# A change to a kernel

A Trainium2 kernel in raw Bass. Each change is traced through the code before it is run; then its result is given, and at the end why.

## The inputs

The reference program's inputs, by name, type and shape:

~~~text
L0_attn_hidden_states: float32 [1, 1024, 256]
L0_attn_q_proj_w: float32 [3072, 256]
L0_attn_kv_a_proj_w: float32 [128, 256]
L0_attn_kv_a_ln_w: float32 [64]
L0_attn_kv_b_proj_w: float32 [4096, 64]
L0_attn_o_proj_w: float32 [256, 2048]
L0_ffn_router_weight: float32 [64, 256]
L0_ffn_gate_up_proj: float32 [64, 256, 192]
L0_ffn_down_proj: float32 [64, 96, 256]
L1_attn_w_f: float32 [256, 256]
L1_attn_w_i: float32 [256, 256]
L1_attn_w_v: float32 [256, 256]
L1_attn_w_q: float32 [256, 256]
L1_attn_w_ro: float32 [256, 256]
L1_attn_w_aux: float32 [256, 256]
L1_attn_w_up: float32 [256, 256]
L1_attn_w_gate: float32 [256, 256]
L1_attn_w_down: float32 [256, 256]
L1_attn_init_state: float32 [256]
L1_ffn_router_w: float32 [256, 8]
L1_ffn_w1: float32 [8, 256, 1024]
L1_ffn_w2: float32 [8, 512, 256]
L1_ffn_w_gate: float32 [256, 1024]
L1_ffn_w_up: float32 [256, 1024]
L1_ffn_w_down: float32 [1024, 256]
~~~

## The kernel

This version passes the check below. Parts that the changes do not touch are left out, as marked.

~~~python
import concourse.bass as bass
from concourse import mybir
from contextlib import ExitStack
P = 128
T, HID = 1024, 256
TILES = T // P
HC = HID // P
HEADS, NOPE, ROPE, VDIM, RANK = 16, 128, 64, 128, 64
QDIM = NOPE + ROPE
PAIRS = HEADS // 2
LN_EPS, RMS_EPS = 1e-5, 1e-6
BANK = 512
MASKED = -1e30
E0, TOP0, CAP, I0 = 64, 8, 128, 96
SLOTS = E0 * CAP
ROW = HID + 2 * TOP0
E1, TOP1, I1, SH = 8, 2, 512, 1024
# ... lines 18 to 23 left out
BLOCKS = T * TOP1 // P + E1 - 1
# ... lines 25 to 27 left out
def build(nc, x, xT, wq, wq_ropeT, wkv_aT, kv_ln, wkv_b, woT, router0T, gate_up0, down0, w_in, init_state,
# ... lines 29 to 33 left out
    with ctx:
        def sb(name, shape, dt=f32):
            return ctx.enter_context(nc.sbuf_tensor(name, shape, dt))
        def sem(name):
            return ctx.enter_context(nc.semaphore(name))
# ... lines 39 to 58 left out
        ident = sb("ident", [P, P])
# ... lines 60 to 91 left out
        pT_hi = [xT_hi[:, 0, 0:BANK], xT_hi[:, 0, BANK:], xT_lo[:, 1, 0:BANK]]
        pT_lo = [xT_lo[:, 0, 0:BANK], xT_lo[:, 0, BANK:], xT_lo[:, 1, BANK:]]
# ... lines 94 to 96 left out
        sgd = sb("sgd", [P, 2, BANK])
# ... lines 98 to 104 left out
        x1 = x1_rows[:, :, 0:HID]
        homes, top_f = x1_rows[:, :, HID:HID + TOP0], x1_rows[:, :, HID + TOP0:]
# ... lines 107 to 109 left out
        earlier = sb("earlier", [P, P], bf16)
        ones_bf = sb("ones_bf", [P, P], bf16)
        iota_e = sb("iota_e", [P, E0])
        spare = cutB4(TILES, TOP0)
# ... lines 114 to 116 left out
        top_v = cutB4(TILES, TOP0)
        top_i = sb("top_i", [P, TILES, TOP0], u32)
# ... lines 119 to 121 left out
        onehot = wkb.rearrange("p h r -> p (h r)")[:, 0:TOP0 * E0].rearrange("p (a b) -> p a b", a=TOP0)
        placed = wkb.rearrange("p h r -> p (h r)")[:, TOP0 * E0:].rearrange("p (a b) -> p a b", a=TOP0)
        place8 = cutB4(TILES, TOP0)
        valid = sb("valid", [P, TILES, TOP0])
        slot = cutB4(TILES, TOP0)
        slot_t = sb("slot_t", [P, TOP0])
        RING = 8
        send_i = sb("send_i", [P, TILES, TOP0], i32)
        home_i = sb("home_i", [P, RING], i32)
        weight = sb("weight", [P, TILES, TOP0])
# ... lines 132 to 140 left out
        mine = area3[:, 7168 + E0:7168 + E0 + 4 * TOP0].rearrange("p (a e k) -> p a e k", a=2, e=2)
        home = area3[:, 7168 + 2 * E0:7168 + 2 * E0 + 2]
        gathered = cutC2(2, TOP0, HID)
# ... lines 144 to 155 left out
        x3T = cutD3(HC, T)
        SC = SH // P
# ... lines 158 to 162 left out
        hs = cutD3(SC, BANK)
# ... lines 164 to 166 left out
        hd, hdT = cutE3(BANK), cutE3(2, BANK)
        yd = hs[:, SC - 1, :].rearrange("p (u n) -> p u n", u=2)
        router1_s = sb("router1_s", [P, HC, E1])
        iota_b = sb("iota_b", [P, BLOCKS])
        iota_r = sb("iota_r", [P, TILES])
        lg1 = sb("lg1", [P, TILES, E1])
        tv1 = sb("tv1", [P, TILES, E1])
# ... lines 174 to 180 stand in the diff
        nblk = sb("nblk", [P, E1])
        ones_e = sb("ones_e", [P, E1])
        blk_end = sb("blk_end", [P, E1])
        blk_start = sb("blk_start", [P, E1])
        own_cmp = sb("own_cmp", [P, BLOCKS, E1])
        owner = sb("owner", [P, BLOCKS])
        owner_i = sb("owner_i", [P, BLOCKS], i32)
# ... lines 188 to 193 left out
        xe_d = nc.dram_tensor("xe_d", (SLOTS + T * TOP0, ROW), f32).ap()
        ye_d = nc.dram_tensor("ye_d", (SLOTS + T * TOP0, HID), f32).ap()
        banks = [ctx.enter_context(nc.psum_tensor(f"scores{u}", [P, 2 * BANK], f32)) for u in range(2)]
        pT = [ctx.enter_context(nc.psum_tensor(f"probsT_ps{u}", [P, BANK], f32)) for u in range(2)]
        misc = ctx.enter_context(nc.psum_tensor("misc_ps", [P, BANK], f32))
        acc = ctx.enter_context(nc.psum_tensor("acc_ps", [P, BANK], f32))
        ctx_ps = misc
        def out_of(n):
            return (half[3] if n > LAST_TWO and n % 2 else acc)[:, 0:HID]
        half = [banks[u][:, b * BANK:(b + 1) * BANK] for u in range(2) for b in range(2)]
        ld_x, ld_xT, ld_kv = (sem(n) for n in ("ld_x", "ld_xT", "ld_kv"))
        ld_head = [sem(f"ld_head{u}") for u in range(2)]
        consts, made = sem("consts"), sem("made")
        x_split, kv_ready, sq_done, keys_done, kT_ps, k_split, lat_split = (
            sem(n) for n in ("x_split", "kv_ready", "sq_done", "keys_done", "kT_ps", "k_split", "lat_split"))
        weff_ps, weff_f32, weff_split, wvo_ps, wvo_done, qT_ps, qT_done = (
            sem(n) for n in ("weff_ps", "weff_f32", "weff_split", "wvo_ps", "wvo_done", "qT_ps", "qT_done"))
        q_half, q_split, scores_ready, max_ready, probs_ready = (
            sem(n) for n in ("q_half", "q_split", "scores_ready", "max_ready", "probs_ready"))
        pT_ps, hi_done, lo_done, ctx_step, ctx_copied, rinv_done, out_ready, out_read = (
            sem(n) for n in ("pT_ps", "hi_done", "lo_done", "ctx_step", "ctx_copied", "rinv_done", "out_ready",
                             "out_read"))
        dve_w, dve_ln = sem("dve_w"), sem("dve_ln")
        dve_step, var_done, rstd_done, x1_done, stored = (
            sem(n) for n in ("dve_step", "var_done", "rstd_done", "x1_done", "stored"))
        block = ctx.enter_context(nc.Block())
        rows_zeroed, homes_made, home_step, home_done = (
            sem(n) for n in ("rows_zeroed", "homes_made", "home_step", "home_done"))
        zeroed, x1T_psd, x1T_done, logits_done, logits_read, chosen_done, place_done, place_read, send_done = (
# ... lines 223 to 228 stand in the diff
        ld_dn = [sem(f"ld_dn{u}") for u in range(RING // 2)]
        ld_xe = [sem(f"ld_xe{u}") for u in range(RING // 2)]
        moved = [sem(f"moved{u}") for u in range(RING)]
        xeT_ps, xeT_done, gu_ready, silu_done, h_done, ye_ps, ye_done = (
            sem(n) for n in ("xeT_ps", "xeT_done", "gu_ready", "silu_done", "h_done", "ye_ps", "ye_done"))
        (ld_wc, combined, comb_step, x2_done, x2T_psd, x2T_done, fi_ready, vq_ready,
         ug_ready, gates_done, mid_step, z_done, r_done, lu_done, mix_ready, mix_read, x3_done) = (
            sem(n) for n in ("ld_wc", "combined", "comb_step", "x2_done", "x2T_psd",
                             "x2T_done", "fi_ready", "vq_ready", "ug_ready", "gates_done", "mid_step", "z_done",
                             "r_done", "lu_done", "mix_ready", "mix_read", "x3_done"))
        gath = [sem(f"gath{u}") for u in range(2)]
        (ld_w1, ld_w2, ld_sh, ld_router1, x3T_ps, x3T_done, lg1_ready, d_step, ch1_done, pl1_ready, slots1_ready,
         sent1, tanh1, consts1, gs_ready, gs_silu, hs_done, sh_ready, sh_read, last_go) = (
            sem(n) for n in ("ld_w1", "ld_w2", "ld_sh", "ld_router1", "x3T_ps", "x3T_done", "lg1_ready", "d_step",
                             "ch1_done", "pl1_ready", "slots1_ready", "sent1", "tanh1", "consts1", "gs_ready",
                             "gs_silu", "hs_done", "sh_ready", "sh_read", "last_go"))
        ld_xd = [sem(f"ld_xd{u}") for u in range(2)]
        st_yd = [sem(f"st_yd{u}") for u in range(2)]
        (xdT_ps, xdT_half, xdT_done, w1_half, w1_split, w1_used, sgd_done, hd_done, hdT_ps, hdT_done, yd_ps, yd_done,
         final_step, result_done) = (
            sem(n) for n in ("xdT_ps", "xdT_half", "xdT_done", "w1_half", "w1_split", "w1_used", "sgd_done", "hd_done", "hdT_ps", "hdT_done", "yd_ps",
                             "yd_done", "final_step", "result_done"))
        st_out = [sem(f"st_out{u}") for u in range(2)]
        rec_ps = [[half[0], half[1], half[2]], [half[3], pT[0], pT[1]]]
        passed = sem("passed")
        root_done = sem("root_done")
        shw_half, shw_split, x3T_half, x3T_split = (sem(n) for n in ("shw_half", "shw_split", "x3T_half", "x3T_split"))
        x1_flat = x1_rows[:].rearrange("p t n -> p (t n)")
        def chain(eng, signal, base=0):
            count = [0]
            def link(ins):
                count[0] += 1
                ins.then_inc(signal, 1)
                eng.wait_ge(signal, base + count[0])
            return link
# ... lines 264 to 282 left out
        def w1_chunk(eng, i):
            e = eng.value_load(owner_i[0:1, bass.ds(i, 1)], min_val=0, max_val=E1 - 1)
# ... lines 285 to 288 left out
        def hold(eng, signal, value):
            eng.wait_ge(signal, value)
            eng.sem_inc(passed, 1)
# ... lines 292 to 321 left out
        def seat_of(what, n):
            return (pT + half[0:3])[seats[seat(what, n)]]
# ... lines 324 to 326 left out
        def row_of(n):
            if n < SHORT:
                return prob_rows[n % 20 // 2][:, n % 2 * BANK:(n % 2 + 1) * BANK]
# ... lines 330 to 336 left out
        def score_bank(n):
            if n < SHORT:
                return half[n % 4]
# ... lines 340 to 355 left out
        def _(sp):
# ... lines 357 to 412 left out
            sp.dma_start(init2[:], init_state).then_inc(ld_router1, 16)
            sp.dma_start(router1_s[:], router1.rearrange("(c p) e -> p c e", p=P)).then_inc(ld_router1, 16)
# ... lines 415 to 419 left out
            for u in range(2):
                sp.wait_ge(sent[u], 16 * TILES * TOP0 // 2)
# ... lines 422 to 427 left out
            homes_v = ye_d[SLOTS:, :].rearrange("(t p k) n -> t p (k n)", p=P, k=TOP0)
            def load_results(t):
                sp.dma_start(gathered[:, t % 2], homes_v[t].rearrange("p (k n) -> p k n", k=TOP0)).then_inc(gath[t % 2], 16)
            for u in range(RING):
                sp.wait_ge(moved[u], 16 * E0 // RING)
# ... lines 433 to 436 left out
            for t in range(TILES):
# ... lines 438 to 440 left out
                if t + 2 < E1:
                    load_w1(t + 2)
                if t >= TILES - 3:
                    dst, src = loads_sh[t - TILES + 3]
                    sp.dma_start(dst, src).then_inc(ld_sh, 16)
            sp.wait_ge(x3_done, TILES)
            for e in range(E1):
# ... lines 448 to 463 left out
        def _(pool):
            pool.memset(ident[:], 0.0).then_inc(made, 1)
# ... lines 466 to 468 left out
            pool.affine_select(out=ident[:], in_=ident[:], compare_op=ALU.not_equal, fill=1.0, base=0,
# ... lines 470 to 473 left out
            pool.tensor_copy(ident_bf[:], ident[:]).then_inc(consts, 1)
            pool.memset(zero_rows[:], 0.0).then_inc(consts0, 1)
            pool.memset(ones_bf[:], 1.0).then_inc(made, 1)
            pool.memset(earlier[:], 1.0).then_inc(made, 1)
            pool.memset(chosen_before[:, 0, :], 0.0).then_inc(made, 1)
            pool.wait_ge(made, 8)
            pool.affine_select(out=earlier[:], in_=earlier[:], compare_op=ALU.is_gt, fill=0.0, base=0,
# ... lines 481 to 483 left out
            pool.iota(spare, pattern=[[P, TILES], [T, TOP0]], base=SLOTS, channel_multiplier=1,
                      allow_small_or_imprecise_dtypes=True).then_inc(consts0, 1)
            pool.iota(iota_b[:], pattern=[[1, BLOCKS]], base=0, channel_multiplier=0,
                      allow_small_or_imprecise_dtypes=True).then_inc(consts1, 1)
            pool.iota(iota_r[:], pattern=[[P, TILES]], base=0, channel_multiplier=0,
                      allow_small_or_imprecise_dtypes=True).then_inc(consts1, 1)
            pool.memset(ones_e[:], 1.0).then_inc(consts1, 1)
            pool.memset(last_eps[:], LN_EPS).then_inc(consts1, 1)
            pool.iota(homes, pattern=[[P * TOP0, TILES], [1, TOP0]], base=SLOTS, channel_multiplier=TOP0,
                      allow_small_or_imprecise_dtypes=True).then_inc(homes_made, 1)
# ... lines 494 to 499 stand in the diff
                qt, h = divmod(2 * m, HEADS)
                two = qT[:, h * T:(h + 2) * T].rearrange("p (h t) -> p h t", h=2)[:, :, qt * P:(qt + 1) * P]
                if m >= 3:
                    pool.wait_ge(scores_ready, 2 * (m - 3) + 2)
                pool.tensor_copy(q_his[m % 3], two).then_inc(q_half, 1)
                pool.wait_ge(q_half, m + 1)
                pool.tensor_tensor(q_los[m % 3], two, q_his[m % 3].bitcast(f32), ALU.subtract).then_inc(q_split, 1)
# ... lines 507 to 509 left out
            def send(t, k):
                pool.wait_ge(send_done, t + 1)
                pool.indirect_dma_start(xe_d, bass.IndirectOffsetOnAxis(send_i[:, t, k:k + 1], 0),
                                        x1_rows[:, t, :], None).then_inc(sent[k % 2], 16)
# ... lines 514 to 518 left out
            def pool_slot(G, i, n):
# ... lines 520 to 522 left out
                if t == 0 and at == 0:
                    pool.wait_ge(homes_made, 2)
                    pool.wait_ge(rows_zeroed, 16 * ROWS_ZEROED)
                if 0 <= t < TILES - 1 and (t < TILES - 2 and at % 2 or t == TILES - 2 and at < TOP0):
                    send(t, at // 2 if t < TILES - 2 else at)
                if SETS + 2 <= G < GROUPS and (G % SETS, i) == (2, 0):
                    rstd_of(tile_of(G) - 1)
            head_slots(pool_slot)
# ... lines 531 to 536 stand in the diff
                pool.indirect_dma_start(ye_d, bass.IndirectOffsetOnAxis(home_i[:, u:u + 1], 0),
                                        ye[:, u, :], None).then_inc(moved[u], 16)
            pool.wait_ge(zeroed, 16 * ZEROINGS)
            for e in range(RING):
                send_home(e, e)
            with pool.Fori(1, E0 // RING) as i:
                for u in range(RING):
                    send_home(RING * i + u, u)
# ... lines 545 to 553 left out
            for t in range(TILES):
                for k in range(TOP1):
                    pool.indirect_dma_start(xd_d, bass.IndirectOffsetOnAxis(slot1[:, t, k:k + 1], 0),
                                            x1[:, t, :], None).then_inc(sent1, 16)
            pool.wait_ge(st_yd[0], 16 * (BLOCKS - BLOCKS // 2))
            pool.wait_ge(st_yd[1], 16 * (BLOCKS // 2))
            for t in range(TILES):
                for k in range(TOP1):
                    pool.indirect_dma_start(last_rows[:, t, k, :], None, yd_d,
                                            bass.IndirectOffsetOnAxis(slot1[:, t, k:k + 1], 0)).then_inc(moved[t], 16)
# ... lines 564 to 566 left out
        def _(act):
# ... lines 568 to 570 left out
            def weff_copy(h, u):
                act.wait_ge(weff_ps, h + 1)
                act.copy(weff[:, u, :, 0:RANK],
# ... lines 574 to 604 left out
            def copy_ctx(G):
# ... lines 606 to 608 left out
                act.copy(ctxT[:, G % 2, :], ctx_ps[:]).then_inc(ctx_copied, 1)
            def copy_x1T(t):
# ... lines 611 to 613 left out
                act.copy(x1T[:], seat_of("rows", t)[:, 0:HID].rearrange("p (c n) -> p c n", c=HC)).then_inc(x1T_done, 1)
# ... lines 615 to 630 left out
            def expert_act(e, u):
                b = u % 2
                act.wait_ge(gu_ready, e + 1)
                act.activation(sg[:, b, :], half[b][0:I0, 0:P], ACT.Silu).then_inc(silu_done, 1)
            def expert_out(e, u):
                act.wait_ge(ye_ps, e + 1)
                if past(e, RING):
                    act.wait_ge(moved[u], turn(e, u) - 16)
                act.copy(ye[:, u, :], half[2 + u % 2][:, 0:HID]).then_inc(ye_done, 1)
# ... lines 640 to 651 left out
            def copy_x2T(t, u):
                act.wait_ge(x2T_psd, t + 1)
                act.copy(x2T[:, u], x1T_ps_c).then_inc(x2T_done, 1)
# ... lines 655 to 669 left out
                act.wait_ge(ug_ready, t + 1)
                act.activation(lgate[:, u], of(c[:, n:]), ACT.Silu).then_inc(gates_done, 1)
                read_out(t, u)
            def read_out(t, u):
                act.wait_ge(z_done, t + 1)
                if past(t, 2):
                    act.wait_ge(mix_ready, t - 1)
                act.activation(readout[:, u], zq[:, u], ACT.Silu, scale=0.5).then_inc(r_done, 1)
# ... lines 678 to 700 stand in the diff
                for n in range(b * SC, (b + 1) * SC):
                    act.wait_ge(gs_ready, n + 1)
                    if n >= 2:
                        act.wait_ge(hs_done, n - 1)
                    act.activation(sgd[:, n % 2, :], half[n % 2], ACT.Silu).then_inc(gs_silu, 1)
                    if n + 2 < (b + 1) * SC:
                        round_weights(n + 2)
            shared_act(0)
            def block_act(i, u):
# ... lines 710 to 712 left out
                act.activation(sgd[:, u, :], half[2 * u], ACT.Silu).then_inc(sgd_done, 1)
            def block_T(i, u):
# ... lines 715 to 717 left out
                act.copy(xdT_hi[:, u], x1T_ps_c).then_inc(xdT_half, 1)
            def round_w1(i, chunks, js):
                for j in js:
                    if past(i, 1):
                        act.wait_ge(w1_used, CHUNKS * (i - 1) + j + 1)
                    act.copy(w1_hi[j], chunks[j]).then_inc(w1_half, 1)
            def block_out(i, u):
# ... lines 725 to 727 left out
                act.copy(yd[:, u, :], acc[:, 0:HID]).then_inc(yd_done, 1)
# ... lines 729 to 731 left out
            act.wait_ge(gs_ready, SC)
            act.wait_ge(slots1_ready, 2)
            act.wait_ge(ld_w1, 16 * E1)
            round_w1(0, w1_chunk(act, 0), range(CHUNKS))
            act.wait_ge(hs_done, SC)
# ... lines 737 to 742 left out
            def block_steps(i, u):
                ahead = before(i, BLOCKS - 2)
                if ahead:
                    block_T(i + 2, u)
                    act.sem_inc(passed, 1)
# ... lines 748 to 753 left out
                if not before(i, BLOCKS - 2):
                    if before(i, BLOCKS - 1):
                        act.wait_ge(w1_used, CHUNKS * BLOCKS)
                    round_weights(SC + i - (BLOCKS - 2))
                block_out(i, u)
            block_steps(0, 0)
            block_steps(1, 1)
            with act.Fori(1, BLOCKS // 2 - 1) as i:
                for u in range(2):
                    block_steps(2 * i + u, u)
            for i in range(BLOCKS - 3, BLOCKS):
# ... lines 765 to 771 stand in the diff
        @block.vector
        def _(dve):
            dve.wait_ge(ld_xT, 16)
            dve.tensor_copy(xT_hi[:], xT_in[:]).then_inc(x_split, 1)
            dve.wait_ge(x_split, 1)
            dve.tensor_tensor(xT_lo[:], xT_in[:], xT_hi[:].bitcast(f32), ALU.subtract).then_inc(x_split, 1)
            def split_weff(h, u, i):
# ... lines 779 to 786 left out
            def wvo_copy(m):
                hold(dve, wvo_ps, 2 * m + 2)
                dve.tensor_copy(wvo[:, bass.ds(2 * m * HID, 2 * HID)], misc[:]).then_inc(wvo_done, 1)
            kv_ps = banks[1][:].rearrange("p (t n) -> p t n", t=TILES)
            dve.wait_ge(sq_done, 1)
            dve.tensor_reduce(ms[:], sq[:], AX.X, ALU.add).then_inc(dve_step, 1)
            dve.wait_ge(dve_step, 1)
            dve.tensor_scalar(ms[:], ms[:], 1.0 / RANK, RMS_EPS, ALU.mult, ALU.add).then_inc(dve_step, 1)
# ... lines 795 to 802 left out
            def split_keys(b):
                part = slice(b * BANK, (b + 1) * BANK)
                dve.wait_ge(kT_ps, b + 1)
                dve.tensor_copy(kT_hi[:, part], acc[:]).then_inc(k_split, 1)
                dve.wait_ge(k_split, 2 * b + 1)
                dve.tensor_tensor(kT_lo[:, part], acc[:], kT_hi[:, part].bitcast(f32), ALU.subtract).then_inc(k_split, 1)
# ... lines 809 to 830 left out
            def add_head(n):
# ... lines 832 to 839 left out
                dve.scalar_tensor_tensor(x1[:, t, :], out_of(n), rinv[:, s, k:k + 1], x1[:, t, :] if h else x_in[:, t, :],
                                         ALU.mult, ALU.add).then_inc(out_read, 1)
            def variance(k, src, eps, s=0):
# ... lines 843 to 846 left out
                dve.tensor_scalar(mv[:, s, 1:2], mv[:, s, 1:2], eps, None, ALU.add).then_inc(var_done, 1)
# ... lines 848 to 853 left out
            def attention_variance(t):
                dve.wait_ge(out_read, (t + 1) * HEADS)
                variance(t, x1[:, t, :], LN_EPS)
            def finish_tile(t):
                normalise(t, x1[:, t, :], x1[:, t, :]).then_inc(x1_done, 1)
# ... lines 859 to 864 left out
            def choose(t):
# ... lines 866 to 879 left out
                if t + 1 < TILES:
                    dve.tensor_tensor(chosen_before[:, t + 1, :], chosen_before[:, t, :], chosen[:, t, :],
                                      ALU.add).then_inc(route_step, 1)
                else:
                    dve.sem_inc(route_step, 1)
                yield
            def assign(t):
                done = 13 * t + 5
                shape = [P, TOP0, E0]
# ... lines 889 to 898 left out
                dve.tensor_reduce(place8[:, t, :], placed, AX.X, ALU.add).then_inc(route_step, 1)
# ... lines 900 to 905 left out
                dve.scalar_tensor_tensor(slot[:, t, :], slot_t[:], float(E0), top_f[:, t, :], ALU.mult,
                                         ALU.add).then_inc(route_step, 1)
# ... lines 908 to 915 left out
                dve.tensor_tensor(send_i[:, t, :], slot_t[:], spare[:, t, :], ALU.add).then_inc(send_done, 1)
                dve.sem_inc(route_step, 1)
# ... lines 918 to 978 left out
            link = chain(dve, route_step, 13 * TILES)
            shape = [P, TILES, TOP0]
            dve.tensor_tensor(weight[:], top_v, top_v[:, :, 0:1].broadcast_to(shape), ALU.subtract).then_inc(exp0, 1)
            dve.wait_ge(exp0, 2)
            link(dve.tensor_reduce(wsum[:], weight[:], AX.X, ALU.add))
            link(dve.reciprocal(wsum[:], wsum[:]))
            link(dve.tensor_tensor(weight[:], weight[:], wsum[:].unsqueeze(2).broadcast_to(shape), ALU.mult))
# ... lines 986 to 991 left out
            def gated(e, u):
# ... lines 993 to 995 left out
                dve.tensor_tensor(hT[:, u % 2, :], sg[:, u % 2, :], half[u % 2][0:I0, P:2 * P], ALU.mult).then_inc(h_done, 1)
            def find_mine(e, u):
# ... lines 998 to 1000 left out
                shape = [P, 2, TOP0]
                dve.tensor_tensor(mine[:, 0], xe[:, u:u + 2, HID + TOP0:],
# ... lines 1003 to 1005 left out
                dve.tensor_tensor(mine[:, 1], mine[:, 0], xe[:, u:u + 2, HID:HID + TOP0], ALU.mult).then_inc(home_step, 2)
            def find_home(e, u):
                dve.wait_ge(home_step, 3 * e + 4)
                if past(e, RING):
                    dve.wait_ge(moved[u], turn(e, u) - 16)
                    dve.wait_ge(moved[u + 1], turn(e, u) - 16)
                dve.tensor_reduce(home, mine[:, 1], AX.X, ALU.add).then_inc(home_step, 2)
# ... lines 1013 to 1044 left out
            def combine(t, u):
                if past(t, 1):
                    dve.wait_ge(x2_done, t)
                for k in range(TOP0):
                    if k == 0:
                        dve.wait_ge(gath[u], 8 * (t - u) + 16)
                    g, w = gathered[:, u, k, :], weight_flat[:, bass.ds(t * TOP0 + k, 1)]
                    total = (y_even, y_odd)[k % 2]
                    if k >= 2:
                        dve.wait_ge(comb_step, TOP0 * t + k - 1)
                    if k == 1:
                        ins = dve.tensor_scalar(total, g, w, None, ALU.mult)
                    else:
                        ins = dve.scalar_tensor_tensor(total, g, w, total if k else x1_flat[:, bass.ds(t * ROW, HID)],
                                                       ALU.mult, ALU.add)
                    ins.then_inc(comb_step, 1)
                dve.wait_ge(comb_step, TOP0 * (t + 1))
                dve.tensor_tensor(y_even, y_even, y_odd, ALU.add).then_inc(combined, 1)
# ... lines 1063 to 1067 left out
            def middle(t, u):
                link = chain(dve, mid_step, 3 * t)
                dve.wait_ge(gates_done, 4 * t + 3)
                link(dve.scalar_tensor_tensor(value[:, u], igate[:, u], 1.0, value[:, u], ALU.add, ALU.mult))
                for c in range(HC):
                    init = init2[:, c:c + 1] if isinstance(t, int) and t == 0 else state[:, 1 - u, c, P - 1:P]
                    link(dve.tensor_tensor_scan(state[:, u, c, :], forget[:, u, c, :], value[:, u, c, :], init,
                                                ALU.mult, ALU.add))
# ... lines 1076 to 1082 left out
            def add_mix(t, u):
                dve.wait_ge(mix_ready, t + 1)
                dve.wait_ge(x2T_done, 2 * t + 2)
                if past(t, 1):
                    dve.wait_ge(x3_done, t)
                dve.tensor_tensor(y[:], acc[:, 0:HID], x1_flat[:, bass.ds(t * ROW, HID)], ALU.add).then_inc(mix_read, 1)
                dve.wait_ge(mix_read, t + 1)
                variance(rank3(t), y[:], LN_EPS, 1)
            def finish_mix(t, u):
                normalise(rank3(t), y[:], x1_flat[:, bass.ds(t * ROW, HID)], 1).then_inc(x3_done, 1)
            weight_flat = weight[:].rearrange("p t k -> p (t k)")
            dve.wait_ge(ld_router1, 32)
            dve.tensor_scalar(init2[:], init2[:], 2.0, None, ALU.mult).then_inc(dve_step, 1)
            dve.wait_ge(weight_done, 1)
            dve.wait_ge(dve_step, 4)
            combine(0, 0)
            def step(t, u):
                if before(t, TILES - 1):
                    combine(t + 1, 1 - u)
                if past(t, 1):
                    add_mix(t - 1, 1 - u)
                middle(t, u)
# ... lines 1105 to 1115 stand in the diff
                for m, w in enumerate((sh_g, sh_u)):
                    ins = dve.tensor_tensor(shw_lo[:, n % 2, m], w[:, :, k * P:(k + 1) * P],
                                            shw_hi[:, n % 2, m].bitcast(f32), ALU.subtract)
                ins.then_inc(shw_split, 1)
            def split_x3(b):
                for c in range(HC):
                    part = slice(b * BANK, (b + 1) * BANK)
                    dve.wait_ge(x3T_half, HC * b + c + 1)
                    dve.tensor_tensor(x3T_lo[:, c, part], x3T[:, c, part], x3T_hi[:, c, part].bitcast(f32),
                                      ALU.subtract).then_inc(x3T_split, 1)
            def shared_gated(b, c):
# ... lines 1127 to 1140 stand in the diff
            link(ins)
            for t in range(TILES):
                ins = dve.max_index(ti1[:, t, :], tv1[:, t, :], lg1[:, t, :])
            link(ins)
            dve.tensor_tensor(weight1[:, :, 0:1], tv1[:, :, 1:2], tv1[:, :, 0:1], ALU.subtract).then_inc(tanh1, 1)
            link(dve.tensor_copy(tf1[:], ti1[:]))
            sh4 = [P, TILES, E1]
# ... lines 1148 to 1160 stand in the diff
            link(dve.tensor_tensor(blk_cmp[:], pl1[:, TILES, :].unsqueeze(2).broadcast_to(sh5),
                                   iota_r[:].unsqueeze(1).broadcast_to(sh5), ALU.is_gt))
            link(dve.tensor_reduce(nblk[:], blk_cmp[:], AX.X, ALU.add))
# ... lines 1164 to 1175 stand in the diff
            link(dve.tensor_reduce(owner[:], own_cmp[:], AX.X, ALU.add))
            dve.tensor_scalar(owner_i[:], owner[:], float(E1 - 1), None, ALU.min).then_inc(slots1_ready, 1)
            dve.wait_ge(tanh1, 2)
            link(dve.tensor_scalar(weight1[:, :, 0:1], weight1[:, :, 1:2], -0.5, 0.5, ALU.mult, ALU.add))
            link(dve.tensor_scalar(weight1[:, :, 1:2], weight1[:, :, 1:2], 0.5, 0.5, ALU.mult, ALU.add))
# ... lines 1181 to 1191 stand in the diff
                if past(i, 1):
                    dve.wait_ge(hdT_ps, i)
                dve.tensor_tensor(hd, sgd[:, u, :], half[2 * u + 1], ALU.mult).then_inc(hd_done, 1)
            def block_hT(i, u):
                dve.wait_ge(hdT_ps, i + 1)
                if past(i, 2):
                    dve.wait_ge(yd_ps, i - 1)
                dve.tensor_copy(hdT[:, u, :], pT[u][:]).then_inc(hdT_done, 1)
            def block_T(i, u):
                dve.wait_ge(xdT_half, i + 1)
                dve.tensor_tensor(xdT_lo[:, u], misc[:, 0:HID].rearrange("p (c n) -> p c n", c=HC), xdT_hi[:, u].bitcast(f32),
# ... lines 1203 to 1208 left out
            dve.wait_ge(ld_w1, 16 * E1)
# ... lines 1210 to 1220 left out
            def block_dve(i, u):
# ... lines 1222 to 1225 left out
                if ahead:
                    dve.sem_inc(passed, 1)
# ... lines 1228 to 1233 left out
                if not before(i, BLOCKS - 2):
                    split_weights(SC + i - (BLOCKS - 2))
            def last_sum(t):
                link = chain(dve, final_step, t)
                dve.wait_ge(moved[t], 16 * (E0 // RING + TOP1))
                if t < TILES // 2:
                    dve.wait_ge(sh_read, t + 1)
                link(dve.scalar_tensor_tensor(result[:, t, :], last_rows[:, t, 0, :], weight1[:, t, 0:1],
                                              (shared if t < TILES // 2 else x1)[:, t, :], ALU.mult, ALU.add))
                dve.scalar_tensor_tensor(result[:, t, :], last_rows[:, t, 1, :], weight1[:, t, 1:2], result[:, t, :],
                                         ALU.mult, ALU.add).then_inc(last_go, 1)
# ... lines 1245 to 1247 left out
            def last_shared(t):
                dve.wait_ge(sh_ready, t + 1)
                dve.wait_ge(last_go, t + 1)
                dve.tensor_tensor(result[:, t, :], result[:, t, :], pT[t % 2][:, 0:HID], ALU.add).then_inc(sh_read, 1)
# ... lines 1252 to 1269 left out
            for c in range(SC):
                if c == SC - 1:
                    for u in range(2):
                        dve.wait_ge(st_yd[u], 16 * (BLOCKS // 2 + (1 - u) * (BLOCKS % 2)))
                shared_gated(1, c)
                if c + 2 < SC:
                    split_weights(SC + c + 2)
                if c >= 2:
                    last_sum(c - 2)
            last_sum(SC - 2)
            last_sum(SC - 1)
# ... lines 1281 to 1294 left out
        def _(pe):
# ... lines 1296 to 1300 left out
            def run_idle(n):
                for _ in range(n):
                    pe.matmul(misc[:, 0:P], ident[:], ident[:], start=True, stop=True)
            pe.wait_ge(consts, 1)
            run_idle(IDLE_START)
# ... lines 1306 to 1312 left out
            def absorb(h, u, i):
# ... lines 1314 to 1322 left out
                pe.matmul(misc[:, u * HID:(u + 1) * HID], wv_h[:, u].rearrange("p a r -> p (a r)"), wo_h[:, u, :],
                          start=True, stop=True).then_inc(wvo_ps, 1)
            def project_q(h, u):
# ... lines 1326 to 1328 left out
                for b in range(2):
                    for c in range(HC):
                        last = product3(banks[u][:, b * BANK:(b + 1) * BANK],
                                        (weff_hi[:, u, c, :], weff_lo[:, u, c, :]),
                                        (xT_hi[:, c, b * BANK:(b + 1) * BANK], xT_lo[:, c, b * BANK:(b + 1) * BANK]),
# ... lines 1334 to 1339 left out
            def transpose_keys(b):
                pe.wait_ge(k_split, 2 * b) if b else pe.wait_ge(keys_done, TILES + 1)
                for t in range(4 * b, 4 * b + 4):
                    last = pe.transpose(acc[:, t % 4 * P:(t % 4 + 1) * P], keys[:, t, :], ident[:])
# ... lines 1344 to 1358 left out
            def scores(n):
# ... lines 1360 to 1365 left out
                for b in range(0, L, BANK):
                    w = min(BANK, L - b)
# ... lines 1368 to 1386 left out
            def transpose_probs(G, k):
# ... lines 1388 to 1390 left out
                for i in range(QUAD):
                    last = pe.transpose(seat_of("block", b)[:, i * P:(i + 1) * P],
                                        row_of(QUAD * G + i)[:, k * P:(k + 1) * P], ident[:])
# ... lines 1394 to 1417 left out
            def transpose_x1(t):
                pe.wait_ge(x1_done, t + 1)
                take_seat("rows", t)
                for c in range(HC):
                    last = pe.transpose(seat_of("rows", t)[:, c * P:(c + 1) * P], x1[:, t, c * P:(c + 1) * P], ident[:])
# ... lines 1423 to 1430 left out
            def count_places(t):
# ... lines 1432 to 1435 left out
                pe.matmul(place_ps, earlier[:], chosen[:, t, :], start=False, stop=True).then_inc(place_done, 1)
# ... lines 1437 to 1451 left out
                    if k >= 2:
                        context(G - 1, k - 2)
            def pe_slot(G, i, n):
                steps(G, 2 * i)
                for m in heads_at(n):
                    scores(m)
                steps(G, 2 * i + 1)
# ... lines 1459 to 1468 stand in the diff
                    pe.wait_ge(xeT_done, e - 1)
                for c in range(HC):
                    last = pe.transpose(pT[u % 2][:, c * P:(c + 1) * P], xe[:, u, c * P:(c + 1) * P], ident[:])
                last.then_inc(xeT_ps, 1)
            def gate_up(e, u):
                b = u % 2
                pe.wait_ge(xeT_done, e + 1)
# ... lines 1476 to 1478 left out
                for part in range(2):
                    for c in range(HC):
                        last = pe.matmul(half[b][0:I0, part * P:(part + 1) * P],
# ... lines 1482 to 1484 left out
            def down(e, u):
# ... lines 1486 to 1490 left out
                pe.matmul(half[2 + b][:, 0:HID], hT[:, b, :], dn_w[:, u, :], start=True, stop=True).then_inc(ye_ps, 1)
# ... lines 1492 to 1509 left out
            def transpose_x2(t, u):
                pe.wait_ge(x2_done, t + 1)
                for c in range(HC):
                    last = pe.transpose(misc[:, c * P:(c + 1) * P], x2[:, u, c * P:(c + 1) * P], ident[:])
# ... lines 1514 to 1523 left out
            def mix(t, u):
                pe.wait_ge(r_done, t + 1)
                pe.wait_ge(lu_done, t + 1)
                if past(t, 1):
                    pe.wait_ge(mix_read, t)
                for m, src in enumerate((readout, local)):
                    for c in range(HC):
                        last = pe.matmul(acc[:, 0:HID], src[:, u, c, :], wo_c[:, m, c, :], start=m + c == 0,
                                         stop=m + c == HC)
# ... lines 1533 to 1538 stand in the diff
                    pe.wait_ge(lu_done, t - 1)
                project(t, u, 0)
                if past(t, 1):
                    mix(t - 1, 1 - u)
                project(t, u, 1)
                if before(t, TILES - 1):
                    transpose_x2(t + 1, 1 - u)
                project(t, u, 2)
# ... lines 1547 to 1566 stand in the diff
                pe.wait_ge(shw_split, n + 1)
                if k == 0:
                    pe.wait_ge(x3T_split, HC * (b + 1))
                if n >= 2:
                    pe.wait_ge(hs_done, n - 1)
                block = slice(b * BANK, (b + 1) * BANK)
                for m, bank in enumerate((half[n % 2], half[2 + n % 2])):
                    for c in range(HC):
# ... lines 1575 to 1577 left out
            def shared_out(b, between=lambda q: None):
                pe.wait_ge(hs_done, (b + 1) * SC)
                for q in range(4):
# ... lines 1581 to 1583 left out
                    for k in range(SC):
                        last = pe.matmul(pT[q % 2][:, 0:HID], hs[:, k, q * P:(q + 1) * P], sh_d[:, k, :],
                                         start=k == 0, stop=k == SC - 1)
                    last.then_inc(sh_ready, 1)
            def block_T(i, u):
# ... lines 1589 to 1591 left out
                for c in range(HC):
                    last = pe.transpose(misc[:, c * P:(c + 1) * P], xd[:, u, c * P:(c + 1) * P], ident[:])
                last.then_inc(xdT_ps, 1)
            def first_rows(q):
                if q >= 2:
                    block_T(q - 2, q - 2)
            shared_in(0, 0)
            shared_in(0, 1)
# ... lines 1600 to 1606 stand in the diff
            shared_out(0, first_rows)
            def owner_of(i):
                return pe.value_load(owner_i[0:1, bass.ds(i, 1)], min_val=0, max_val=E1 - 1)
            def block_in(i, u):
                pe.wait_ge(xdT_done, i + 1)
                if past(i, 2):
                    pe.wait_ge(hd_done, i - 1)
                for part in range(2):
                    for c in range(HC):
# ... lines 1616 to 1618 left out
                        product3(half[2 * u + part], (xdT_hi[:, u, c, :], xdT_lo[:, u, c, :]), (w1_hi[j], w1_lo[j]),
                                 c == 0, c == HC - 1).then_inc(w1_used, 1)
            def block_hT(i, u):
# ... lines 1622 to 1624 left out
                for c in range(I1 // P):
                    last = pe.transpose(pT[u][:, c * P:(c + 1) * P], hd[:, c * P:(c + 1) * P], ident[:])
                last.then_inc(hdT_ps, 1)
            def block_out(i, u, e):
# ... lines 1629 to 1631 left out
                for c in range(I1 // P):
                    last = pe.matmul(acc[:, 0:HID], hdT[:, u, c * P:(c + 1) * P],
# ... lines 1634 to 1636 left out
            def block_pe(i, u):
# ... lines 1638 to 1640 left out
                pe.sem_inc(passed, 1)
# ... lines 1642 to 1647 left out
            pe.wait_ge(ld_w1, 16 * E1)
            pe.wait_ge(ld_w2, 16 * E1)
# ... lines 1650 to 1658 left out
            for k in range(SC):
# ... lines 1660 to 1702 left out
~~~

## The check

Each version is built for the chip and then run in the instruction-level simulator with its race detector on. The run must end, and the outputs must be finite and agree with the reference within bounds. A version can fail by a data race, a semaphore race, a deadlock, NaN or inf, wrong values, a read of memory that it has not written, or a refusal by the build. The simulator fills memory that was never written with NaN and refuses most reads of bytes that still belong to an earlier tile.

## Change 1, to the kernel above

~~~diff
--- before.py
+++ after.py
@@ -174,7 +174,8 @@
         ti1 = sb("ti1", [P, TILES, E1], u32)
         tf1 = sb("tf1", [P, TILES, E1])
         oh1 = sb("oh1", [P, TILES, TOP1, E1])
-        ch1 = sb("ch1", [P, TILES, E1], bf16)
+        tally = sb("tally", [P, 3, 4 + TILES, E1], bf16)
+        ch1 = tally[:, 0, 4:, :]
         cb1 = sb("cb1", [P, TILES + 1, E1], bf16)
         pl1 = sb("pl1", [P, TILES + 1, E1])
         blk_cmp = sb("blk_cmp", [P, E1, TILES])
@@ -223,6 +224,7 @@
             sem(n) for n in ("zeroed", "x1T_psd", "x1T_done", "logits_done", "logits_read", "chosen_done",
                              "place_done", "place_read", "send_done"))
         sent = [sem(f"sent0_{u}") for u in range(2)]
+        last_sends = sem("last_sends")
         consts0, route_step, exp0, weight_done = (
             sem(n) for n in ("consts0", "route_step", "exp0", "weight_done"))
         ld_gu = [sem(f"ld_gu{u}") for u in range(RING // 2)]
@@ -494,6 +496,7 @@
             pool.iota(no_home, pattern=[[1, E0]], base=0, channel_multiplier=E0,
                       allow_small_or_imprecise_dtypes=True).then_inc(homes_made, 1)
             pool.memset(cb1[:, 0, :], 0.0).then_inc(consts1, 1)
+            pool.memset(tally[:], 0.0).then_inc(consts1, 1)
             pool.wait_ge(dve_step, 2)
             pool.tensor_tensor(rms[:], ms[:], minus_half[:], ALU.pow).then_inc(dve_step, 1)
             def split_q(m):
@@ -531,6 +534,7 @@
             rstd_of(TILES - 1)
             for k in range(TOP0):
                 send(TILES - 1, k)
+                pool.sem_inc(last_sends, 1)
             def send_home(e, u):
                 hold(pool, ye_done, e + 1)
                 hold(pool, home_done, e + 2 - u % 2)
@@ -678,23 +682,28 @@
             x1T_ps_c = misc[:, 0:HID].rearrange("p (c n) -> p c n", c=HC)
             copy_x2T(0, 0)
             steps_two(act, gates)
-            for b in range(2):
-                act.wait_ge(x3T_ps, b + 1)
-                act.copy(x3T[:, 0, b * BANK:(b + 1) * BANK], half[b]).then_inc(x3T_done, 1)
             def round_weights(n):
                 k = n % SC
                 if n >= 2:
                     act.wait_ge(gs_ready, n - 1)
                 for m, w in enumerate((sh_g, sh_u)):
                     act.copy(shw_hi[:, n % 2, m], w[:, :, k * P:(k + 1) * P]).then_inc(shw_half, 1)
-            act.wait_ge(x3T_done, 4)
-            act.wait_ge(ld_sh, 48)
-            round_weights(0)
-            for b in range(2):
+            def round_x3(b):
                 for c in range(HC):
                     act.copy(x3T_hi[:, c, b * BANK:(b + 1) * BANK],
                              x3T[:, c, b * BANK:(b + 1) * BANK]).then_inc(x3T_half, 1)
+            act.wait_ge(ld_sh, 48)
+            round_weights(0)
+            for c in range(HC):
+                act.wait_ge(x3T_ps, c + 1)
+                act.copy(x3T[:, c, 0:BANK], half[2 * c]).then_inc(x3T_done, 1)
+            act.wait_ge(x3T_done, HC)
+            round_x3(0)
+            act.wait_ge(x3T_ps, 3)
+            act.copy(x3T[:, 0, BANK:], half[1]).then_inc(x3T_done, 1)
             round_weights(1)
+            act.wait_ge(x3T_done, 2 * HC)
+            round_x3(1)
             act.wait_ge(tanh1, 1)
             act.activation(weight1[:, :, 1:2], weight1[:, :, 0:1], ACT.Tanh, scale=0.5).then_inc(tanh1, 1)
             def shared_act(b):
@@ -765,7 +774,7 @@
                 block_steps(i, i % 2)
             act.wait_ge(hd_done, BLOCKS)
             shared_act(1)
-            act.wait_ge(consts1, 5)
+            act.wait_ge(consts1, 6)
             for t in range(TILES // 2, TILES):
                 act.wait_ge(dve_ln, 2 * (3 * TILES + t) + 2)
                 act.activation(root[:, t:t + 1], mv[:, t, 1:2], ACT.Sqrt, bias=last_eps[:]).then_inc(root_done, 1)
@@ -1105,11 +1114,6 @@
                 if past(t, 1):
                     finish_mix(t - 1, 1 - u)
             steps_two(dve, step)
-            add_mix(TILES - 1, 1)
-            finish_mix(TILES - 1, 1)
-            for b in range(2):
-                dve.wait_ge(x3T_ps, b + 3)
-                dve.tensor_copy(x3T[:, 1, b * BANK:(b + 1) * BANK], half[2 + b]).then_inc(x3T_done, 1)
             def split_weights(n):
                 k = n % SC
                 dve.wait_ge(shw_half, 2 * n + 2)
@@ -1127,14 +1131,16 @@
                 n = b * SC + c
                 dve.wait_ge(gs_silu, n + 1)
                 dve.tensor_tensor(hs[:, c, :], sgd[:, n % 2, :], half[2 + n % 2], ALU.mult).then_inc(hs_done, 1)
-            dve.wait_ge(ld_sh, 48)
-            dve.wait_ge(x3T_done, 4)
             split_weights(0)
+            add_mix(TILES - 1, 1)
+            finish_mix(TILES - 1, 1)
+            dve.wait_ge(x3T_ps, 4)
+            dve.tensor_copy(x3T[:, 1, BANK:], half[3]).then_inc(x3T_done, 1)
             split_x3(0)
             split_weights(1)
             link = chain(dve, d_step)
             dve.wait_ge(lg1_ready, 1)
-            dve.wait_ge(consts1, 5)
+            dve.wait_ge(consts1, 6)
             link(dve.tensor_copy(lg1[:], misc[:, 0:TILES * E1].rearrange("p (t e) -> p t e", t=TILES)))
             for t in range(TILES):
                 ins = dve.max(tv1[:, t, :], lg1[:, t, :])
@@ -1148,13 +1154,13 @@
             for k in range(TOP1):
                 link(dve.tensor_tensor(oh1[:, :, k, :], iota_e[:, 0:E1].unsqueeze(1).broadcast_to(sh4),
                                        tf1[:, :, k:k + 1].broadcast_to(sh4), ALU.is_equal))
-            link(dve.tensor_tensor(ch1[:], oh1[:, :, 0, :], oh1[:, :, 1, :], ALU.add))
-            for t in range(TILES):
-                link(dve.tensor_tensor(cb1[:, t + 1, :], cb1[:, t, :], ch1[:, t, :], ALU.add))
+            link(dve.tensor_tensor(ch1, oh1[:, :, 0, :], oh1[:, :, 1, :], ALU.add))
+            shared_gated(0, 0)
+            split_weights(2)
+            for m in range(3):
+                onto = tally[:, m + 1, 4:, :] if m < 2 else cb1[:, 1:, :]
+                link(dve.tensor_tensor(onto, tally[:, m, 4:, :], tally[:, m, 4 - 2 ** m:4 + TILES - 2 ** m, :], ALU.add))
             dve.sem_inc(ch1_done, 1)
-            for c in range(2):
-                shared_gated(0, c)
-                split_weights(c + 2)
             dve.wait_ge(pl1_ready, 1)
             link(dve.tensor_copy(pl1[:], acc[:, 0:(TILES + 1) * E1].rearrange("p (t e) -> p t e", e=E1)))
             sh5 = [P, E1, TILES]
@@ -1164,12 +1170,16 @@
             link(dve.tensor_tensor_scan(blk_end[:], ones_e[:], nblk[:], 0.0, ALU.mult, ALU.add))
             link(dve.tensor_tensor(blk_start[:], blk_end[:], nblk[:], ALU.subtract))
             link(dve.tensor_scalar(blk_start[:], blk_start[:], float(P), None, ALU.mult))
+            shared_gated(0, 1)
+            split_weights(3)
             link(dve.tensor_tensor(pl1[:, 0:TILES, :], pl1[:, 0:TILES, :],
                                    blk_start[:].unsqueeze(1).broadcast_to(sh4), ALU.add))
             for k in range(TOP1):
                 link(dve.tensor_tensor(oh1[:, :, k, :], oh1[:, :, k, :], pl1[:, 0:TILES, :], ALU.mult))
             link(dve.tensor_reduce(sl1[:], oh1[:], AX.X, ALU.add))
             dve.tensor_copy(slot1[:], sl1[:]).then_inc(slots1_ready, 1)
+            shared_gated(0, 2)
+            split_weights(4)
             sh6 = [P, BLOCKS, E1]
             link(dve.tensor_tensor(own_cmp[:], blk_end[:].unsqueeze(1).broadcast_to(sh6),
                                    iota_b[:].unsqueeze(2).broadcast_to(sh6), ALU.is_le))
@@ -1181,11 +1191,12 @@
             def add_shared(t):
                 dve.wait_ge(sh_ready, t + 1)
                 dve.tensor_tensor(shared[:, t, :], pT[t % 2][:, 0:HID], x1[:, t, :], ALU.add).then_inc(sh_read, 1)
-            split_x3(1)
-            for c in range(2, SC):
+            for c in range(3, SC):
                 shared_gated(0, c)
                 if c + 2 < SC:
                     split_weights(c + 2)
+                if c == 3:
+                    split_x3(1)
             def block_gated(i, u):
                 dve.wait_ge(sgd_done, i + 1)
                 dve.wait_ge(w1_used, CHUNKS * (i + 1))
@@ -1459,10 +1470,18 @@
                 if 0 <= G - 2 < GROUPS:
                     output(QUAD * (G - 2) + i)
             head_slots(pe_slot)
+            run_idle(6)
             transpose_x1(TILES - 1)
             route(TILES - 1)
             pe.wait_ge(logits_read, TILES)
             count_places(TILES - 1)
+            run_idle(14)
+            pe.wait_ge(send_done, TILES)
+            run_idle(12)
+            for j in range(TOP0):
+                pe.wait_ge(last_sends, j + 1)
+                run_idle(5)
+            run_idle(10)
             def transpose_rows(e, u):
                 pe.wait_ge(ld_xe[u // 2], turn(e, u))
                 if past(e, 2):
@@ -1533,6 +1552,13 @@
                 last.then_inc(mix_ready, 1)
             pe.wait_ge(ld_wc, 32)
             pe.wait_ge(ye_done, E0)
+            run_idle(8)
+            for u in range(RING - 4, RING):
+                pe.wait_ge(moved[u], 16 * E0 // RING)
+                run_idle(5)
+            run_idle(10)
+            pe.wait_ge(gath[0], 16)
+            run_idle(20)
             def step(t, u):
                 pe.wait_ge(x2T_done, 2 * t + 1)
                 if past(t, 2):
@@ -1547,20 +1573,28 @@
             transpose_x2(0, 0)
             steps_two(pe, step)
             mix(TILES - 1, 1)
+            def transpose_x3(tiles):
+                for c in range(HC):
+                    for t in tiles:
+                        last = pe.transpose(half[2 * c + t // 4][:, t % 4 * P:(t % 4 + 1) * P],
+                                            x1[:, t, c * P:(c + 1) * P], ident[:])
+                        if t % 4 == 3:
+                            last.then_inc(x3T_ps, 1)
+            def route1(b):
+                pe.wait_ge(x3T_done, HC * (b + 1))
+                for t in range(4 * b, 4 * b + 4):
+                    for c in range(HC):
+                        last = pe.matmul(misc[:, t * E1:(t + 1) * E1], x3T[:, c, t * P:(t + 1) * P], router1_s[:, c, :],
+                                         start=c == 0, stop=c == HC - 1)
+                return last
+            pe.wait_ge(x3_done, TILES - 1)
+            transpose_x3(range(4))
+            transpose_x3(range(4, TILES - 1))
+            pe.wait_ge(ld_router1, 32)
+            route1(0)
             pe.wait_ge(x3_done, TILES)
-            for c in range(HC):
-                for t in range(TILES):
-                    last = pe.transpose(half[2 * c + t // 4][:, t % 4 * P:(t % 4 + 1) * P],
-                                        x1[:, t, c * P:(c + 1) * P], ident[:])
-                    if t % 4 == 3:
-                        last.then_inc(x3T_ps, 1)
-            pe.wait_ge(x3T_done, 4)
-            pe.wait_ge(ld_router1, 32)
-            for t in range(TILES):
-                for c in range(HC):
-                    last = pe.matmul(misc[:, t * E1:(t + 1) * E1], x3T[:, c, t * P:(t + 1) * P], router1_s[:, c, :],
-                                     start=c == 0, stop=c == HC - 1)
-            last.then_inc(lg1_ready, 1)
+            transpose_x3([TILES - 1])
+            route1(1).then_inc(lg1_ready, 1)
             pe.wait_ge(ld_sh, 48)
             def shared_in(b, k):
                 n = b * SC + k
@@ -1600,7 +1634,7 @@
             pe.wait_ge(ch1_done, 1)
             n = TILES * E1
             pe.matmul(acc[:, 0:n], ones_bf[:], cb1[:, 0:TILES, :].rearrange("p t e -> p (t e)"), start=True, stop=False)
-            pe.matmul(acc[:, 0:n], earlier[:], ch1[:].rearrange("p t e -> p (t e)"), start=False, stop=True)
+            pe.matmul(acc[:, 0:n], earlier[:], ch1.rearrange("p t e -> p (t e)"), start=False, stop=True)
             pe.matmul(acc[:, n:n + E1], ones_bf[:], cb1[:, TILES, :], start=True, stop=True).then_inc(pl1_ready, 1)
             for k in range(2, SC):
                 shared_in(0, k)
~~~

### Trace

1. Hunks in order.
- `ch1` becomes a slice of a new bf16 `tally` [P,3,12,8].
- New semaphore `last_sends`.
- Pool clears `tally` and raises `consts1` a sixth time.
- Pool increments `last_sends` after each send of the last tile.
- ACT rounds weights 0 early and copies x3T in three parts: half[0], half[2], then half[1].
- ACT's and DVE's `consts1` waits go from 5 to 6.
- DVE drops its half[2] copy, moves `split_weights(0)` ahead of the last mix, and loses its `ld_sh` and `x3T_done` waits.
- The serial count becomes three doubling adds; `shared_gated` 0 to 2 and `split_weights` 2 to 4 are spread between chain links; `split_x3(1)` moves after c=3.
- PE gains idle matmuls on `misc[:, 0:P]` and waits on `send_done`, `last_sends`, `moved`, `gath[0]`.
- PE splits the x3 transposes and the second router by tile.

2. Doubling adds: do they give `cb1`? Let a0..a7 stand at `tally[:,0,4:12]`.
- m=0 adds indices 3:11 (shift 1) into plane 1.
- m=1 adds indices 2:10 (shift 2) into plane 2.
- m=2 adds indices 0:8 (shift 4) into `cb1[:, 1:, :]`.

Entry 7 gathers a0..a7, entry 0 only a0 plus zero padding. All sums are at most 8 and exact in bf16. Source and destination planes differ, so no operand overlaps itself.

3. Who writes the padding 0:4 of each plane? `pool.memset(tally[:], 0.0).then_inc(consts1, 1)`. Printed `consts1` increments: iota_b, iota_r, ones_e, last_eps, cb1, tally, so six. DVE's `wait_ge(consts1, 6)` precedes the `ch1` write, so the Pool memset cannot wipe it. PE reads `ch1` and `cb1` after `ch1_done`, issued behind the links' completion waits. `ch1.rearrange` flattens 8 contiguous rows of 8 elements, so it stays one run. Growth is 448 bytes per partition.

4. Idle matmuls against readers of `misc`. During attention `ctx_ps = misc`, read by ACT's `copy_ctx`. The idle run follows `head_slots(pe_slot)`, whose last slots issue `output` for the final group; that output consumes `ctxT`, so the last copy should be finished, though its wait is in left-out lines. The bank of `place_ps` is also left out; row transposes sit in `seat_of`, which holds pT and half[0:3], not misc. No printed line puts places or logits of this stage in misc. In the expert stage the printed PSUM targets are pT and half. The idle run before `gath[0]` precedes `transpose_x2(0, 0)` on PE, and matmuls complete in order, so ACT's copy sees the transpose.

5. Can PE's new waits hang? `send_done` 8 needs `count_places(7)`, issued before. `last_sends` reaches 8 from Pool's eight `sem_inc`; Pool needs only `send_done` and its own earlier work there. `moved[4..7]` reaches 16*64/8 = 128 through `send_home`, which needs `ye_done` and `home_done`, and PE has already passed `ye_done` 64. `gath[0]` reaches 16 from `load_results(0)`, issued after SP's waits on `moved`.

6. Could two increments meet the `gath[0]` wait? The second load on gath[0] is tile 2, reusing slot 0, so it belongs after combine 0, which itself waits for `gath[0]` 16; the exact SP line is left out. The first load alone meets 16. Later `moved[t]` increments follow the `st_yd` waits, far behind these PE waits.

7. Early weights: `split_weights(0)` reads `sh_g` and `sh_u` without the removed `ld_sh` wait. It waits for `shw_half` 2, which ACT raises after `act.wait_ge(ld_sh, 48)`; the order carries over. Does a cycle arise, with DVE holding back finish_mix(7)? The third load is issued in SP's loop at t=7; lines 438-440 are left out, but `sp.wait_ge(x3_done, TILES)` comes only after that loop, so the loop is not shown to need the last x3. DVE's combine(7) runs in step(6), before the new stall. PE's mix(7) needs ACT's read-out and DVE's middle, both already issued.

8. Does `shw_hi` or `shw_lo` share bytes with something still live before mix(7), such as `readout` or `local`? Their cuts are in left-out lines, so no fault is shown. The DVE add uses `y[:]` and `x1_flat`, and no printed line ties those to `shw_hi` or `shw_lo`.

9. PSUM reuse by x3: PE now waits only for `x3_done` 7. rec_ps for tile 7 covers half[3], pT[0], pT[1]; for tile 6 half[0..2]. `mix(7)` waits for `r_done` and `lu_done` 8, which stand behind tile 7's gates, z and local products, and with them tile 6's. The old readers are done.

10. Run of x3T. Tiles 0-3 go to half[0] (`x3T_ps` 1) and half[2] (2). Tiles 4-6 go to half[1] and half[3] without increments. ACT copies half[0] and half[2] while PE writes half[1] and half[3]: different banks, so the collision rule in the Trainium skill's PSUM page is not met. `route1(0)` waits for `x3T_done` 2, both from ACT, since increments 3 and 4 need `x3T_ps` 3 and 4, raised after `route1(0)`. Tile 7 raises `x3T_ps` 3 (half[1], ACT) and 4 (half[3], DVE). ACT may read half[1] while PE fills half[3]. `route1(1)` waits for 4. The router writes misc after tile 7's x2T was copied, since project 7 waited for it. Each tile's start and stop pair in misc finishes before the next tile starts, so cleared has_written bits harm no open group.

11. Rounding and splits. `round_x3(0)` follows `x3T_done` 2; DVE's `split_x3(0)` waits for `x3T_half` 1 and 2. `round_weights(1)` raises `shw_half` 4 before `split_weights(1)`. `round_x3(1)` follows `x3T_done` 4, and `split_x3(1)` waits for 3 and 4 long after. Each destination is written before its reader's count.

12. Interleaving, n=0: PE raises `gs_ready` 1, ACT applies silu, DVE multiplies; ACT rounds weights 2 after `gs_ready` 1, and `split_weights(2)` takes `shw_half` 6. n=1: `shared_in(0, 1)` precedes PE's `ch1_done` wait, so `gs_silu` 2 does not depend on later DVE work. n=2: PE needs `shw_split` 3 and `hs_done` 1, both issued before `pl1_ready` is awaited; DVE reaches `shared_gated(0, 2)` after it. n=3: `shw_split` 4 and `hs_done` 2 are available. From c=3 to 7 the splits run 5, 6, 7. `shared_in(1, ...)` needs `x3T_split` 4, raised at c=3. ACT's tanh waits for `tanh1` 1, issued by DVE before `shared_gated(0, 0)`, so no circle forms.

13. Weighing: counts, banks and prefix sums agree everywhere printed. The riskiest new access is ACT's copy of half[0] and half[2] while PE fills the sibling banks, closed by `act.wait_ge(x3T_ps, c + 1)` and the distinct `half[2 * c + t // 4]`. What remains is a possible overlay of the early `shw_hi` write, or of `place_ps` on misc, which no printed line shows. The forecast is a pass.

Verdict before the run: it passes the check (chance of passing: 76 in 100).

### Result

The version passed the check. It also gave the right result on a Trainium2 chip.

## Why change 1 passed

A near version failed with a semaphore race:

~~~text
SemaphoreRace: PE (I-9582) waits for semaphore $154 sent0_0 >= 464, which can be met by Pool (I-479) (incremented it to 16), Pool (I-495) (incremented it to 32), Pool (I-513) (incremented it to 48), Pool (I-529) (incremented it to 64), Pool (I-545) (incremented it to 80), Pool (I-561) (incremented it to 96), Pool (I-579) (incremented it to 112), Pool (I-595) (incremented it to 128), Pool (I-611) (incremented it to 144), Pool (I-627) (incremented it to 160), Pool (I-645) (incremented it to 176), Pool (I-661) (incremented it to 192), Pool (I-677) (incremented it to 208), Pool (I-693) (incremented it to 224), Pool (I-711) (incremented it to 240), Pool (I-727) (incremented it to 256), Pool (I-74 [cut]
~~~

From that version to this one:

~~~diff
--- before.py
+++ after.py
@@ -225,4 +225,5 @@
                              "place_done", "place_read", "send_done"))
         sent = [sem(f"sent0_{u}") for u in range(2)]
+        last_sends = sem("last_sends")
         consts0, route_step, exp0, weight_done = (
             sem(n) for n in ("consts0", "route_step", "exp0", "weight_done"))
@@ -534,4 +535,5 @@
             for k in range(TOP0):
                 send(TILES - 1, k)
+                pool.sem_inc(last_sends, 1)
             def send_home(e, u):
                 hold(pool, ye_done, e + 1)
@@ -1478,6 +1480,7 @@
             run_idle(12)
             for j in range(TOP0):
-                pe.wait_ge(sent[j % 2], 16 * ((TILES - 1) * TOP0 // 2 + j // 2 + 1))
+                pe.wait_ge(last_sends, j + 1)
                 run_idle(5)
+            run_idle(10)
             def transpose_rows(e, u):
                 pe.wait_ge(ld_xe[u // 2], turn(e, u))
~~~

The place most easily broken is PE's new pacing beside the last tile's eight sends. `send` puts `16` on `sent[k % 2]` with nothing printed to hold back the next send on that semaphore, so several can be in flight together.

The near version waited with `16 * ((TILES - 1) * TOP0 // 2 + j // 2 + 1)`. For j = 0 that is 16 * (28 + 1) = 464, the value in the message, while `sent[0]` ends at 16 * 32 = 512. Three later sends can raise it too. The message lists many Pool sends that can meet the wait. The Trainium skill's DMA page gives the same rule: with two DMAs in flight on one semaphore, early engine completions of a later one can fill the count.

This version counts `pool.sem_inc(last_sends, 1)`, one increment after another from Pool's own queue, so each value of `pe.wait_ge(last_sends, j + 1)` has one source. It marks issue, not landing, which suffices because the next instructions are only idle matmuls. Real completion stays with SP's `sp.wait_ge(sent[u], 16 * TILES * TOP0 // 2)`, the full 512.

`moved` (128) is awaited at its stage total. `gath[0]` at 16 is met by its first load.

The trace in hindsight. The forecast was right. Recounted: 448 bytes, shifts 1, 2 and 4, six `consts1` increments, 128 on `moved`, `shw_split` 3 with `hs_done` 1.

The weak place is coverage. Step 5 tested `last_sends` for a hang only; step 6 asked which increments can meet a wait, but only for `gath[0]` and, in one sentence, `moved`. The near version's risk, partial waits on a DMA semaphore with several sends in flight, was never asked of the sends, and step 13 named the x3 bank copies as riskiest instead.

Steps 4, 6, 7 and 8 leaned on left-out lines: `place_ps`, the second load of `gath[0]`, SP's loop gates and the `shw_hi` cut. The pass settles these doubts for the simulator, and the chip's right result agrees.

To carry over. When a change adds a wait on a semaphore raised by several DMAs in flight, check that each increment the value does not count is ordered after the wait or after the increments that it counts. For mere pacing, a count raised by the issuing engine in its own order passed here.
